# A change to a kernel

A Trainium2 kernel in Tile. Each change is traced through the code before it is run; then its result is given, and at the end why.

## The inputs

From the reference program:

~~~python
kernel_name = 'mk_adj_resnorm_d4_adj_128_c7d676'
~~~

The reference program's inputs, by name, type and shape:

~~~text
x: float32 [2708, 128]
adj: float32 [2708, 2708]
L0_gnn_W: float32 [128, 128]
L0_gnn_a: float32 [256, 1]
L1_gnn_W: float32 [128, 128]
L1_gnn_b: float32 [128]
L2_gnn_W: float32 [128, 128]
L2_gnn_a: float32 [64]
L3_gnn_msg_w: float32 [128, 256]
L3_gnn_msg_b: float32 [128]
L3_gnn_upd_w: float32 [128, 256]
L3_gnn_upd_b: float32 [128]
L3_gnn_ln_w: float32 [128]
L3_gnn_ln_b: float32 [128]
~~~

## The kernel

This version passes the check below. Parts that the changes do not touch are left out, as marked.

~~~python
from contextlib import ExitStack
import concourse.bass as bass
import concourse.tile as tile
from concourse import mybir
from concourse._compat import with_exitstack
from concourse.masks import make_identity
F32 = mybir.dt.float32
BF16 = mybir.dt.bfloat16
I32 = mybir.dt.int32
U32 = mybir.dt.uint32
AF = mybir.ActivationFunctionType
ALU = mybir.AluOpType
AX = mybir.AxisListType
PSUM = bass.MemoryType.PSUM
DRAM = bass.MemoryType.DRAM
P = 128
BANK = 512
LN_EPS = 1e-5
# ... lines 19 to 22 left out
HEADS = 4
SLOTS = 24
# ... lines 25 to 62 left out
):
    nc = tc.nc
    N, D = x.shape
    NB = -(-N // P)
    NF = N // P
    NP = NB * P
    NC = -(-N // BANK)
    HD = D // HEADS
    HSCALE = float(HD) ** -0.5
    RESIDENT = 4
    HALVES = (range(0, 3), range(3, NC))
    def rows(b):
        return min(P, N - b * P)
    def blk(b):
        return slice(b * P, (b + 1) * P)
    const = ctx.enter_context(tc.tile_pool(name="s_const", bufs=1))
    small = ctx.enter_context(tc.tile_pool(name="s_small", bufs=3))
    dram = ctx.enter_context(tc.tile_pool(name="s_dram", bufs=1, space=DRAM))
    W_ = 2 * D + 2 * HEADS + 2
    XD = const.tile([P, NB, W_], F32, name="XD")
    X = XD[:, :, :D]
    XP = XD[:, :, D : W_ - 2]
    H = XP[:, :, :D]
    DD = XD[:, :, W_ - 2 :]
    nc.gpsimd.memset(X[:, NF:, :], 0.0)
    for k in (slice(0, NF // 2), slice(NF // 2, NF)):
# ... lines 89 to 91 left out
    nc.sync.dma_start(X[: rows(NF), NF, :], x[NF * P :, :])
    TAB = const.tile([P, sum(w for _, w in TABLE)], F32, name="TAB")
    nc.scalar.dma_start(TAB, consts)
    part, at = {}, 0
# ... lines 96 to 98 left out
    ident = part["ident"]
    def load_row(q, t, src):
        q.dma_start(t, src.partition_broadcast(P))
    W0 = const.tile([P, D], F32, name="W0")
    nc.scalar.dma_start(W0, w0)
    A1 = const.tile([P, D], F32, name="A1")
    load_row(nc.scalar, A1, a0[:D, :].rearrange("d o -> (d o)"))
    DG = const.tile([P, NB], F32, name="DG")
    nc.scalar.dma_start(DG, diag)
# ... lines 108 to 114 stand in the diff
    nc.gpsimd.memset(AJI, 0.0)
    for h in range(HEADS):
        k = slice(h * HD, (h + 1) * HD)
        nc.gpsimd.dma_start(AJI[k, h : h + 1], a2[:HD, :])
        nc.gpsimd.dma_start(AJI[k, HEADS + h : HEADS + h + 1], a2[HD:, :])
    WD = const.tile([P, D], F32, name="WD")
    nc.gpsimd.dma_start(WD, msgT[D:, :])
    W3 = const.tile([P, 3 * D], F32, name="W3")
    nc.gpsimd.dma_start(W3[:, :D], msgT[:D, :])
# ... lines 124 to 128 left out
    for i, src in enumerate((msg_b, msg_b, upd_b)):
        nc.gpsimd.dma_start(BIAS[:1, i * D : (i + 1) * D], src.partition_broadcast(1))
    LN_W = const.tile([P, D], F32, name="LN_W")
    load_row(nc.gpsimd, LN_W, ln_w)
    LN_B = const.tile([P, D], F32, name="LN_B")
    load_row(nc.gpsimd, LN_B, ln_b)
    LT = const.tile([P, P], F32, name="LT")
    nc.gpsimd.tensor_copy(LT, part["lt"])
    ONES = const.tile([P, P], F32, name="ONES")
    nc.vector.memset(ONES, 1.0)
    LANE = const.tile([P, P], BF16, name="LANE")
    nc.gpsimd.tensor_copy(LANE, part["lane"])
    SUM = const.tile([P, NB], F32, name="SUM")
    HALF = const.tile([P, NB], F32, name="HALF")
    nc.gpsimd.memset(HALF, -0.5)
    FL = const.tile([P, 8], F32, name="FL")
    nc.gpsimd.memset(FL, 0.0)
    V = const.tile([P, NB, SLOTS], F32, name="V")
    nc.gpsimd.memset(V, 0.0)
    LIDX = const.tile([P, NB, SLOTS], U32, name="LIDX")
# ... lines 149 to 156 stand in the diff
        t = small.tile(shape, F32, name=f"rs_t{tag}")
        keep(nc.vector.tensor_scalar(
            y.bitcast(I32), v.bitcast(I32), -0.5, float(0x5F3759DF), ALU.mult, ALU.add
        ))
        for step in range(3):
            keep(nc.vector.scalar_tensor_tensor(t, y, -0.5, y, ALU.mult, ALU.mult))
# ... lines 163 to 190 stand in the diff
        t = ps.tile([P, BANK], F32, name=name)
        for i, b in enumerate(blocks):
            nc.tensor.transpose(t[:, blk(i)], b, ident)
        xt = small.tile([P, BANK], F32, name="xt")
        nc.scalar.copy(xt[:, : len(blocks) * P], t[:, : len(blocks) * P])
        return xt
    HAVE = const.tile([P, NB], F32, name="HAVE")
    CNT = const.tile([P, NB], F32, name="CNT")
    stage = ExitStack()
    lists = stage.enter_context(tc.tile_pool(name="s_lists", bufs=1))
    held = stage.enter_context(tc.tile_pool(name="s_held", bufs=1))
    S = lists.tile([P, NP], F32, name="S")
    nc.gpsimd.memset(S[:, N:], 0.0)
    ACC = lists.tile([P, NB, 4], F32, name="ACC")
    UW = lists.tile([P, NB, 4], BF16, name="UW")
    nc.vector.memset(UW[:, :, 3:4], 1.0)
    F4 = lists.tile([P, NB, 4], BF16, name="F4")
    nc.vector.memset(F4[:, :, 3:4], 1.0)
    f = lists.tile([P, NB], F32, name="f")
    resident = {}
    def parts(dst, src, pool, n):
        rest = pool.tile([P, n], F32, name=f"rest{n}")
        nc.vector.tensor_copy(dst[:, :, 0], src)
        nc.vector.tensor_tensor(rest, src, dst[:, :, 0], ALU.subtract)
        nc.vector.tensor_copy(dst[:, :, 1], rest)
        nc.vector.tensor_tensor(rest, rest, dst[:, :, 1], ALU.subtract)
        nc.vector.tensor_copy(dst[:, :, 2], rest)
    with (
        tc.tile_pool(name="s1", bufs=1) as one,
        tc.tile_pool(name="s1h", bufs=4) as stream,
        tc.tile_pool(name="s1b", bufs=2) as sb,
        tc.tile_pool(name="s1_ps", bufs=2, space=PSUM) as ps,
        tc.tile_pool(name="s1_w", bufs=1, space=PSUM) as pw,
    ):
# ... lines 225 to 229 left out
        for bs in groups(4):
            n = len(bs)
            g = slice(bs[0], bs[-1] + 1)
            xt = transposed([X[:, b, :] for b in bs], ps)
# ... lines 234 to 237 left out
            for i, b in enumerate(bs):
                junk = sb.tile([P, D], F32, name="junk")
# ... lines 240 to 243 left out
            for jb in bs:
# ... lines 245 to 249 left out
                    sign = stream.tile([P, N], BF16, name="hi")
# ... lines 251 to 253 left out
                    a = stream.tile([P, N], BF16, name="hi")
# ... lines 255 to 257 left out
                for ib in range(NB):
                    nc.tensor.matmul(
                        ws[:, ib, :], m[:r, blk(ib)], UW[:r, jb, :],
                        start=jb == 0 and ib == 0, stop=jb == NB - 1,
                        skip_group_check=True,
                    )
        t = ps.tile([P, BANK], F32, name="tr_ps")
# ... lines 265 to 275 left out
        ends = one.tile([P, 2], F32, name="ends")
# ... lines 277 to 279 left out
        t = ps.tile([P, BANK], F32, name="tr_ps")
        nc.tensor.transpose(t[:2, :P], ends, ident)
        top = one.tile([2, 1], F32, name="top")
# ... lines 283 to 289 left out
        nc.scalar.activation(f, e, AF.Exp, bias=neg[:, 0:1])
# ... lines 291 to 296 left out
    def order(ps, nat):
        K = 32
        room = [nat.tile([P, N - 1], F32, name="nat") for _ in range(2)]
        at = [0, 0]
# ... lines 301 to 314 left out
        shape = [P, NB, K]
        oh = table_of(space(0, NB * K, BF16), K)
        compare(oh, shape, deg, part["kk"])
        before = table_of(space(0, (NB + 1) * K, BF16), K)
# ... lines 319 to 330 left out
        t = ps.tile([P, BANK], F32, name="q_ps")[:, :K]
# ... lines 332 to 335 left out
        place = table_of(space(0, NB * K, F32), K)
# ... lines 337 to 345 left out
        hi = space(0, NB, F32).bitcast(I32)
        nc.vector.tensor_scalar(hi, ri, 7, None, ALU.logical_shift_right)
        nc.vector.tensor_scalar(ri, ri, P - 1, None, ALU.bitwise_and)
        hif = space(0, NB, F32)
        nc.vector.tensor_copy(hif, hi)
# ... lines 351 to 355 left out
        shape = [P, NB, NB]
        on = table_of(space(1, NB * NB, BF16), NB)
        compare(on, shape, hif, part["kk"][:, :NB])
        B = space(1, 2 * NB * NB, BF16).rearrange("p (b a k) -> p b a k", a=2, k=NB)
        nc.vector.tensor_tensor(
            B[:, :, 0, :], on, part["kk"][:, :NB].unsqueeze(2).to_broadcast(shape), ALU.mult
        )
        nc.vector.tensor_scalar(B[:, :, 1, :], on, part["part"], None, ALU.mult)
        t = ps.tile([P, BANK], F32, name="q_ps")[:, : 2 * NB]
# ... lines 365 to 367 left out
                start=b == 0, stop=b == NB - 1,
            )
        nc.vector.tensor_scalar(PERMF, t[:, :NB], float(P), None, ALU.mult)
        nc.vector.tensor_tensor(PERMF, PERMF, t[:, NB:], ALU.add)
        nc.vector.tensor_copy(PERM, PERMF)
        self1 = space(0, NB, F32)
        nc.vector.tensor_scalar(self1, DG, 0.0, None, ALU.is_gt)
        nc.vector.tensor_tensor(DD[:, :, 1], ACC[:, :, 3], self1, ALU.subtract)
# ... lines 376 to 389 stand in the diff
        def load(b):
            if b < NB:
                t = tiles[b] = nat.tile([P, N - 1], F32, name="nat")
# ... lines 393 to 411 stand in the diff
            pieces = (1, 8, 16)[rounds - 1]
            if pieces == 1:
                pinned(nc.vector.max(V[:, b, 0:8], t))
                yield 1.0
            else:
                c = junk.tile([P, 16 * 8], F32, name="cand")[:, : 8 * pieces]
                for k in range(pieces):
                    at = slice((N - 1) * k // pieces, (N - 1) * (k + 1) // pieces)
                    pinned(nc.vector.max(c[:, 8 * k : 8 * k + 8], t[:, at]))
                for k in range(rounds):
                    o = V[:, b, 8 * k : 8 * k + 8]
                    pinned(nc.vector.max(o, c))
                    if k < rounds - 1:
                        pinned(nc.vector.match_replace(c, o, c, -1.0))
                yield 1.0 + 0.1 * rounds
            for k in range(rounds):
                s = slice(8 * k, 8 * k + 8)
# ... lines 429 to 436 stand in the diff
    TS = dram.tile([NP, W_], F32, name="TS")
    H2 = lists.tile([P, NB, D], F32, name="H2")
    with (
        tc.tile_pool(name="l_at", bufs=4) as stream,
        tc.tile_pool(name="l_nat", bufs=3) as nat,
        tc.tile_pool(name="l_junk", bufs=1) as junk,
        tc.tile_pool(name="l_s", bufs=2) as sb,
        tc.tile_pool(name="l_acc", bufs=3, space=PSUM) as pa,
        tc.tile_pool(name="l_z", bufs=1, space=PSUM) as pz,
        tc.tile_pool(name="l_t", bufs=2, space=PSUM) as pt,
    ):
        short = junk.tile([P, BANK], F32, name="short")
        nc.gpsimd.memset(short, 0.0)
        signs = [junk.tile([P, 3 * BANK], BF16, name=f"sign{i}") for i in range(2)]
        passes = entries(nat, junk)
        due = [0.0]
        def search(n):
            due[0] += n
            while due[0] > 0.0:
                done = next(passes, None)
                if done is None:
# ... lines 458 to 508 stand in the diff
            streamed = [jb for jb in range(NB) if jb not in resident]
            turn = streamed + sorted(resident) if h else sorted(resident) + streamed
            def product(n, jb, a, i):
# ... lines 512 to 529 stand in the diff
                else:
                    a = stream.tile([P, 3 * BANK], F32, name="ah")[:, : hi - lo]
                    nc.sync.dma_start(a[:r], adjT[jb * P : jb * P + r, lo:hi])
                if n < NB - (RESIDENT if h else 1):
                    for i in range(len(half)):
                        product(n, jb, a, i)
# ... lines 536 to 634 stand in the diff
    X3 = late.tile([P, NB, D], F32, name="X3")
    with (
        tc.tile_pool(name="l2", bufs=1) as one,
# ... lines 638 to 645 stand in the diff
                pinned(G_.indirect_dma_start(
                    ga[:, i, :], None, TA, bass.IndirectOffsetOnAxis(ap=LIDX[:, b, 0:1], axis=0)
                ))
        for k, bs in enumerate(sets):
            nc.sync.dma_start(
                OWN[:, bs[0] : bs[-1] + 1, :],
                TS[bs[0] * P : (bs[-1] + 1) * P, :].rearrange("(b p) c -> p b c", p=P),
            )
        XO = OWN[:, :, :D]
# ... lines 655 to 742 stand in the diff
        tc.tile_pool(name="l3", bufs=1) as one,
        tc.tile_pool(name="l3_g", bufs=4) as gp,
        tc.tile_pool(name="l3_w", bufs=2) as wp,
        tc.tile_pool(name="l3_o", bufs=3) as op,
        tc.tile_pool(name="l3_s", bufs=3) as sb,
        tc.tile_pool(name="l3_ps", bufs=2, space=PSUM) as ps,
    ):
        X3B = one.tile([P, NB, D], F32, name="X3B")
        pinned(V_.tensor_tensor(W3[:, D : 2 * D], W3[:, :D], WD, ALU.add))
        pinned(V_.tensor_tensor(X3B, X3, LN_B.unsqueeze(1).to_broadcast([P, NB, D]), ALU.add))
        def conditions():
            has = one.tile([P, NB, SLOTS], F32, name="has")
            pinned(V_.tensor_scalar(has, V, 0.0, None, ALU.is_gt))
            count = one.tile([P, NB], F32, name="count")
            for b in range(NB):
                pinned(V_.tensor_reduce(count[:, b : b + 1], has[:, b, : CAPS[b]], AX.X, ALU.add))
            pinned(V_.tensor_tensor(count, count, OWN[:, :, W_ - 1], ALU.not_equal))
            pinned(V_.tensor_reduce(FL[:, 4:5], count, AX.X, ALU.max))
            odd = one.tile([P, NB], F32, name="odd")
            pinned(V_.tensor_tensor(odd, CNT, HAVE, ALU.not_equal))
            pinned(V_.tensor_reduce(FL[:, 2:3], odd, AX.X, ALU.max))
            same = one.tile([P, NB, SLOTS - 1], F32, name="same")
            pinned(V_.tensor_tensor(same, V[:, :, 1:], V[:, :, : SLOTS - 1], ALU.is_equal))
            pinned(V_.tensor_tensor(same, same, V[:, :, 1:], ALU.mult))
            pinned(V_.tensor_reduce(FL[:, 3:4], same, AX.XY, ALU.max))
            gap = one.tile([P, NB], F32, name="gap")
            pinned(V_.tensor_tensor(gap, V[:, :, 0], OWN[:, :, W_ - 2], ALU.max))
            pinned(V_.tensor_tensor(gap, gap, V[:, :, 1], ALU.subtract))
            pinned(V_.tensor_scalar(gap, gap, 4e-7, None, ALU.is_lt))
            pinned(V_.scalar_tensor_tensor(gap, PERMF, float(N), gap, ALU.is_lt, ALU.mult))
# ... lines 773 to 785 left out
        place = {k: (i, k - lo) for i, (lo, hi) in enumerate(SETS) for k in range(lo, hi)}
        ys, sums, mids, Gs, Ms, Ws, ready = {}, {}, {}, {}, {}, {}, []
# ... lines 788 to 822 left out
        def update(k):
# ... lines 824 to 832 left out
            if not j:
                ys[i] = op.tile([P, 4, D], F32, name="yo")
                sums[i] = op.tile([P, 4, 2], F32, name="mv")
# ... lines 836 to 845 left out
        def norms(i):
            lo, hi = SETS[i]
# ... lines 848 to 873 left out
        def stores(k):
            while ready and ready[0][0] <= k:
                _, b, h = ready.pop(0)
# ... lines 877 to 923 left out
):
    nc = tc.nc
    N, D = x.shape
    NB = -(-N // P)
    NF = N // P
    NC = -(-N // BANK)
    HD = D // HEADS
    HSCALE = float(HD) ** -0.5
    def rows(b):
        return min(P, N - b * P)
    def cols(c):
        return slice(c * BANK, min(N, (c + 1) * BANK))
    const = ctx.enter_context(tc.tile_pool(name="const", bufs=1))
    small = ctx.enter_context(tc.tile_pool(name="small", bufs=4))
    dram = ctx.enter_context(tc.tile_pool(name="scratch", bufs=1, space=DRAM))
    ident = const.tile([P, P], F32, name="ident")
    make_identity(nc, ident)
    X = const.tile([P, NB, D], F32, name="X")
    XT = const.tile([P, N], F32, name="XT")
    H = const.tile([P, NB, D], F32, name="H")
# ... lines 944 to 947 left out
    def load_row(src, name):
        t = const.tile([P, D], F32, name=name)
        nc.sync.dma_start(t, src.partition_broadcast(P))
        return t
# ... lines 952 to 958 left out
    W1 = load_weight(w1T, "W1")
    W2 = load_weight(w2, "W2")
# ... lines 961 to 964 left out
    B1 = load_row(b1, "B1")
# ... lines 966 to 987 left out
    def normalise(Y):
        v = small.tile([P, NB], F32, name="ln_v")
        nc.vector.tensor_scalar(v, MV[:, :, 1], LN_EPS, None, ALU.add)
        rstd = small.tile([P, NB], F32, name="ln_r")
        inverse_sqrt(rstd, v, [P, NB])
        for b in range(NB):
            r = rows(b)
            nc.vector.tensor_scalar(
                Y[:r, b, :], Y[:r, b, :], MV[:r, b, 0:1], rstd[:r, b : b + 1],
                ALU.subtract, ALU.mult,
            )
# ... lines 999 to 1001 left out
            t = ps.tile([P, BANK], F32, name="tr_ps")
# ... lines 1003 to 1007 left out
    def project(b, w, ps, name="pj_ps"):
# ... lines 1009 to 1037 left out
    with (
        tc.tile_pool(name="l0a", bufs=1) as sb,
        tc.tile_pool(name="l0a_ps", bufs=2, space=PSUM) as ps,
# ... lines 1041 to 1052 left out
    with (
        tc.tile_pool(name="l0b", bufs=3) as sb,
        tc.tile_pool(name="l0b_ps", bufs=1, space=PSUM) as ps,
    ):
        acc = ps.tile([2, NC * BANK], F32, name="e_ps")
        for b in range(NB):
            r = rows(b)
            at = sb.tile([P, N], F32, name="at")
# ... lines 1061 to 1077 left out
    with (
        tc.tile_pool(name="l0c_e", bufs=1) as eb,
        tc.tile_pool(name="l0c", bufs=2) as sb,
        tc.tile_pool(name="l0c_t", bufs=3, space=PSUM) as ps,
        tc.tile_pool(name="l0c_o", bufs=2, space=PSUM) as pso,
    ):
# ... lines 1084 to 1087 left out
        for b in range(NB):
# ... lines 1089 to 1098 left out
            top = small.tile([P, 1], F32, name="top")
# ... lines 1100 to 1107 left out
            pt = sb.tile([P, NB, P], F32, name="pt")
# ... lines 1109 to 1121 left out
    dinv = const.tile([P, NB], F32, name="dinv")
    with (
        tc.tile_pool(name="l1", bufs=3) as sb,
        tc.tile_pool(name="l1s", bufs=1) as one,
    ):
        d1 = one.tile([P, NB], F32, name="d1")
# ... lines 1128 to 1146 left out
                at = sb.tile([P, N], F32, name="at")
# ... lines 1148 to 1218 left out
                    top = small.tile([P, 1], F32, name="top")
# ... lines 1220 to 1228 left out
                    pt = sb.tile([P, NB, P], F32, name="pt")
# ... lines 1230 to 1247 left out
        S = H
# ... lines 1249 to 1274 left out
                    row = db.tile([P, N], F32, name="row")
# ... lines 1276 to 1346 left out
    arrays, args = {}, []
# ... lines 1348 to 1363 left out
~~~

## The check

Each version is built for the chip and then run in the instruction-level simulator with its race detector on. The run must end, and the outputs must be finite and agree with the reference within bounds. A version can fail by a data race, a semaphore race, a deadlock, NaN or inf, wrong values, a read of memory that it has not written, or a refusal by the build. The simulator fills memory that was never written with NaN and refuses most reads of bytes that still belong to an earlier tile. Tile gives a tile its slot at its first write; tiles of one tag take their slots in the order in which the code first writes them, while other ready work may be reordered; a deadlock over slots is found when the kernel is built.

## Change 1, to the kernel above

~~~diff
--- before.py
+++ after.py
@@ -108,7 +108,8 @@
     W1 = const.tile([P, D], F32, name="W1")
     nc.gpsimd.dma_start(W1, w1T)
     B1 = const.tile([P, D], F32, name="B1")
-    load_row(nc.gpsimd, B1, b1)
+    nc.gpsimd.memset(B1, 0.0)
+    nc.gpsimd.dma_start(B1[:1, :], b1.partition_broadcast(1))
     W2 = const.tile([P, D + 2 * HEADS], F32, name="W2")
     nc.gpsimd.dma_start(W2[:, :D], w2)
     AJI = const.tile([P, 2 * HEADS], F32, name="AJI")
@@ -149,8 +150,17 @@
     PERM = const.tile([P, NB], U32, name="PERM")
     PERMF = const.tile([P, NB], F32, name="PERMF")
     RANK = const.tile([P, NB], U32, name="RANK")
+    V_, S_, T_, G_ = nc.vector, nc.scalar, nc.tensor, nc.gpsimd
+    newest = {}
     def pinned(i):
-        tc.keep_in_program_order(i)
+        e = i.ins.engine
+        if e in newest:
+            tc.add_manual_dep(
+                i.ins, newest[e].name,
+                mybir.DependencyInfo(mybir.DependencyClass.NoSync, mybir.DependencyReason.DATA),
+                reason="order",
+            )
+        newest[e] = i.ins
         return i
     def rsqrt(dst, v, shape, tag, keep=lambda i: i):
         y = small.tile(shape, F32, name=f"rs_y{tag}")
@@ -163,28 +173,32 @@
             keep(nc.vector.tensor_tensor(t, t, v, ALU.mult))
             to = dst if step == 2 else y
             keep(nc.vector.scalar_tensor_tensor(to, t, 1.5, y, ALU.add, ALU.mult))
-    def normalise(dst, src, bs):
+    def norm_sums(bs):
         n = len(bs)
         mean = small.tile([P, n], F32, name=f"ln_a{n}")
-        pinned(nc.gpsimd.tensor_scalar(mean, SUM[:, bs[0] : bs[-1] + 1], -1.0 / D, None, ALU.mult))
         low = small.tile([P, n], F32, name=f"ln_b{n}")
-        pinned(nc.gpsimd.tensor_scalar(low, mean, float(D) ** -0.5, None, ALU.mult))
         var = small.tile([P, n], F32, name=f"ln_v{n}")
-        for i in range(n):
-            junk = small.tile([P, D], F32, name="squares")
-            nc.scalar.activation(
-                junk, src[i], AF.Square, bias=low[:, i : i + 1], scale=float(D) ** -0.5,
-                accum_out=var[:, i : i + 1],
-            )
         rstd = small.tile([P, n], F32, name=f"ln_r{n}")
-        pinned(nc.gpsimd.tensor_scalar(var, var, LN_EPS, None, ALU.add))
-        pinned(nc.gpsimd.tensor_tensor(rstd, var, HALF[:, :n], ALU.pow))
         away = small.tile([P, n], F32, name=f"ln_m{n}")
-        pinned(nc.gpsimd.tensor_tensor(away, mean, rstd, ALU.mult))
-        for i in range(n):
-            nc.scalar.activation(
-                dst[i], src[i], AF.Identity, bias=away[:, i : i + 1], scale=rstd[:, i : i + 1]
-            )
+        pinned(G_.tensor_scalar(mean, SUM[:, bs[0] : bs[-1] + 1], -1.0 / D, None, ALU.mult))
+        pinned(G_.tensor_scalar(low, mean, float(D) ** -0.5, None, ALU.mult))
+        def squares():
+            for i, b in enumerate(bs):
+                junk = small.tile([P, D], F32, name="squares")
+                pinned(S_.activation(
+                    junk, X[:, b, :], AF.Square, bias=low[:, i : i + 1], scale=float(D) ** -0.5,
+                    accum_out=var[:, i : i + 1],
+                ))
+            pinned(G_.tensor_scalar(var, var, LN_EPS, None, ALU.add))
+            pinned(G_.tensor_tensor(rstd, var, HALF[:, :n], ALU.pow))
+            pinned(G_.tensor_tensor(away, mean, rstd, ALU.mult))
+        def norm():
+            for i, b in enumerate(bs):
+                pinned(S_.activation(
+                    X[:, b, :], X[:, b, :], AF.Identity, bias=away[:, i : i + 1],
+                    scale=rstd[:, i : i + 1],
+                ))
+        return squares, norm
     def groups(n):
         return [range(b, min(b + n, NB)) for b in range(0, NB, n)]
     def transposed(blocks, ps, name="tr_ps"):
@@ -376,14 +390,15 @@
         nc.vector.tensor_copy(DD[:, :, 0], DG)
     def degrees(ps, dinv, bs):
         n = len(bs)
-        g = slice(bs[0], bs[-1] + 1)
         t = ps.tile([P, BANK], F32, name="q_ps")[:, : 2 * n].rearrange("p (b k) -> p b k", k=2)
         for i, b in enumerate(bs):
-            nc.tensor.matmul(t[:, i, :], S[:, blk(b)], ONES[:, :2], start=True, stop=True)
-        d1 = small.tile([P, n], F32, name=f"d1{n}")
-        nc.vector.tensor_scalar(d1, t[:, :, 0], 1.0, 1e-30, ALU.add, ALU.max)
-        pinned(nc.gpsimd.tensor_tensor(dinv[:, g], d1, HALF[:, :n], ALU.pow))
-    IX = lists.tile([P, NB, SLOTS], U32, name="IX")
+            pinned(T_.matmul(t[:, i, :], S[:, blk(b)], ONES[:, :2], start=True, stop=True))
+        def rest():
+            d1 = small.tile([P, n], F32, name=f"d1{n}")
+            pinned(V_.tensor_scalar(d1, t[:, :, 0], 1.0, 1e-30, ALU.add, ALU.max))
+            pinned(G_.tensor_tensor(dinv[:, bs[0] : bs[-1] + 1], d1, HALF[:, :n], ALU.pow))
+        return rest
+    IX = const.tile([P, NB, SLOTS], U32, name="IX")
     nc.gpsimd.memset(IX, 0)
     def entries(nat, junk):
         tiles = {}
@@ -393,19 +408,16 @@
                 pinned(nc.gpsimd.indirect_dma_start(
                     t, None, adjo, bass.IndirectOffsetOnAxis(ap=PERM[:, b : b + 1], axis=0)
                 ))
-        def columns(bs):
+        def firsts(bs):
             g = slice(bs[0], bs[-1] + 1)
-            shape = [P, len(bs), SLOTS]
-            j = small.tile(shape, F32, name="jf")
-            nc.vector.tensor_copy(j, IX[:, g, :])
-            up = small.tile(shape, F32, name="up")
-            nc.vector.tensor_tensor(
-                up, j, PERMF[:, g].unsqueeze(2).to_broadcast(shape), ALU.is_ge
-            )
-            nc.vector.tensor_tensor(j, j, up, ALU.add)
-            nc.vector.tensor_copy(LIDX[:, g, :], j)
+            j = small.tile([P, NB], F32, name="jf")[:, g]
+            up = small.tile([P, NB], F32, name="up")[:, g]
+            pinned(V_.tensor_copy(j, IX[:, g, 0]))
+            pinned(V_.tensor_tensor(up, j, PERMF[:, g], ALU.is_ge))
+            pinned(V_.tensor_tensor(LIDX[:, g, 0], j, up, ALU.add))
         for b in range(3):
             load(b)
+        yield 0.0
         for b in range(NB):
             t = tiles.pop(b)
             rounds = -(-CAPS[b] // 8)
@@ -429,8 +441,8 @@
                 pinned(nc.vector.max_index(IX[:, b, s], V[:, b, s], t))
                 if k == rounds - 1:
                     load(b + 3)
-                    if b % 4 == 3 or b == NB - 1:
-                        columns(range(b - b % 4, b + 1))
+                    if b == 15 or b == NB - 1:
+                        firsts(range(0 if b == 15 else 16, b + 1))
                 yield 1.0
     dinv = lists.tile([P, NB], F32, name="dinv")
     TA = dram.tile([NP, D + HEADS], F32, name="TA")
@@ -458,51 +470,81 @@
                     break
                 due[0] -= done
         def scaled(jb):
-            nc.scalar.activation(H[:, jb, :], H[:, jb, :], AF.Copy, scale=f[:, jb : jb + 1])
-        waiting = []
-        def places():
-            while waiting:
-                b = waiting.pop(0)
-                i = pinned(nc.gpsimd.indirect_dma_start(
-                    TS, bass.IndirectOffsetOnAxis(ap=RANK[:, b : b + 1], axis=0), XD[:, b, :], None
+            pinned(S_.activation(H[:, jb, :], H[:, jb, :], AF.Copy, scale=f[:, jb : jb + 1]))
+        def finish(layer, bs, sT):
+            n = len(bs)
+            g = slice(bs[0], bs[-1] + 1)
+            o = pt.tile([P, BANK], F32, name="o_ps")
+            for j in range(n):
+                pinned(T_.transpose(o[:, blk(j)], sT[:, blk(j)], ident))
+            yield
+            if layer:
+                y = sb.tile([P, 4, D], F32, name="y1")
+                for j, b in enumerate(bs):
+                    pinned(S_.activation(
+                        y[:, j, :], o[:, blk(j)], AF.Relu, scale=dinv[:, b : b + 1]
+                    ))
+            for j, b in enumerate(bs):
+                pinned(V_.scalar_tensor_tensor(
+                    X[:, b, :], y[:, j, :] if layer else o[:, blk(j)],
+                    1.0 if layer else RZ[:, b : b + 1], X[:, b, :], ALU.mult, ALU.add,
+                    accum_out=SUM[:, b : b + 1],
                 ))
-                tc.declare_no_dep(i.ins, group="TS", reason="each row has a place of its own")
-                tc.add_to_no_dep_group("TS", i.ins)
-        def before1(bs):
-            xs = [X[:, b, :] for b in bs]
-            normalise(xs, xs, bs)
-            xt = transposed(xs, pt, "o_ps")
-            t = pt.tile([P, BANK], F32, name="q_ps").rearrange("p (b k) -> p b k", k=D)
-            for i, b in enumerate(bs):
-                nc.tensor.matmul(t[:, i, :], xt[:, blk(i)], W1, start=True, stop=True)
-            n = len(bs)
-            y = small.tile([P, 4, D], F32, name="h1")
-            nc.vector.tensor_tensor(
-                y[:, :n], t[:, :n], B1.unsqueeze(1).to_broadcast([P, n, D]), ALU.add
-            )
-            for i, b in enumerate(bs):
-                nc.scalar.activation(H2[:, b, :], y[:, i, :], AF.Copy, scale=dinv[:, b : b + 1])
-        def before2(bs):
-            xs = [X[:, b, :] for b in bs]
-            normalise(xs, xs, bs)
-            places()
-            xt = transposed(xs, pt, "o_ps")
-            for k in range(0, len(bs), 2):
-                b2 = bs[k : k + 2]
-                n = len(b2)
-                t = pt.tile([P, BANK], F32, name="q_ps")[:, : 2 * (D + 2 * HEADS)]
-                t = t.rearrange("p (b k) -> p b k", k=D + 2 * HEADS)
-                for i, b in enumerate(b2):
-                    nc.tensor.matmul(t[:, i, :], xt[:, blk(b - bs[0])], W2, start=True, stop=True)
-                nc.scalar.copy(XP[:, b2[0] : b2[-1] + 1, :], t[:, :n, :])
-            nc.sync.dma_start(
-                TA[bs[0] * P : (bs[-1] + 1) * P, :].rearrange("(b p) c -> p b c", p=P),
-                XP[:, bs[0] : bs[-1] + 1, : D + HEADS],
-            )
-            g = slice(bs[0], bs[-1] + 1)
-            nc.vector.tensor_tensor(X[:, g, :], X[:, g, :], H[:, g, :], ALU.add)
-            waiting.extend(bs)
-        def half_of(layer, h, weights, each, finish):
+            squares, norm = norm_sums(bs)
+            yield
+            yield
+            squares()
+            yield
+            yield
+            norm()
+            yield
+            o = pt.tile([P, BANK], F32, name="o_ps")
+            for j, b in enumerate(bs):
+                pinned(T_.transpose(o[:, blk(j)], X[:, b, :], ident))
+            yield
+            xt = small.tile([P, BANK], F32, name="xt")
+            pinned(S_.copy(xt[:, : n * P], o[:, : n * P]))
+            yield
+            if layer:
+                K = D + 2 * HEADS
+                ts = []
+                for k in range(0, n, 2):
+                    m = min(2, n - k)
+                    t = pt.tile([P, BANK], F32, name="q_ps")[:, : 2 * K]
+                    ts.append((k, m, t.rearrange("p (b k) -> p b k", k=K)))
+                    for i in range(m):
+                        pinned(T_.matmul(
+                            ts[-1][2][:, i, :], xt[:, blk(k + i)], W2, start=True, stop=True
+                        ))
+                yield
+                for k, m, t in ts:
+                    b = bs[0] + k
+                    pinned(S_.copy(XP[:, b : b + m, :], t[:, :m, :]))
+                yield
+                yield
+                nc.sync.dma_start(
+                    TA[bs[0] * P : (bs[-1] + 1) * P, :].rearrange("(b p) c -> p b c", p=P),
+                    XP[:, g, : D + HEADS],
+                )
+                for b in bs:
+                    i = G_.indirect_dma_start(
+                        TS, bass.IndirectOffsetOnAxis(ap=RANK[:, b : b + 1], axis=0),
+                        XD[:, b, :], None,
+                    )
+                    tc.declare_no_dep(i.ins, group="TS", reason="each row has a place of its own")
+                    tc.add_to_no_dep_group("TS", i.ins)
+            else:
+                t = pt.tile([P, BANK], F32, name="q_ps").rearrange("p (b k) -> p b k", k=D)
+                for i in range(n):
+                    pinned(T_.matmul(t[:, i, :], ONES, B1, start=True, stop=False))
+                    pinned(T_.matmul(t[:, i, :], xt[:, blk(i)], W1, start=False, stop=True))
+                yield
+                for i, b in enumerate(bs):
+                    pinned(S_.activation(
+                        H2[:, b, :], t[:, i, :], AF.Copy, scale=dinv[:, b : b + 1]
+                    ))
+            yield
+        def half_of(layer, h, weights, each, end, later):
             half = HALVES[h]
             lo, hi = half[0] * BANK, min(N, (half[-1] + 1) * BANK)
             acc = [pa.tile([P, BANK], F32, name="acc") for _ in half]
@@ -512,18 +554,22 @@
                 k = slice((half[i] * BANK) - lo, min(N, (half[i] + 1) * BANK) - lo)
                 w = k.stop - k.start
                 own = layer == 1 and jb in range(half[i] * 4, half[i] * 4 + 4)
-                nc.tensor.matmul(
+                pinned(T_.matmul(
                     acc[i][:, :w], weights[: rows(jb), jb, :], a[: rows(jb), k],
                     start=n == 0, stop=n == NB - 1 and not own,
-                )
+                ))
                 if own:
                     k = blk(jb - half[i] * 4)
-                    nc.tensor.matmul(
+                    pinned(T_.matmul(
                         acc[i][:, k.start : min(k.stop, w)], weights[: rows(jb), jb, :],
                         ident[: rows(jb), : rows(jb)], start=False, stop=n == NB - 1,
-                    )
+                    ))
+            steps = [(2 + 5 * i, finish(*args)) for i, args in enumerate(later)]
             last = []
             for n, jb in enumerate(turn):
+                now = [s for k, s in steps if k <= n]
+                for s in now:
+                    next(s, None)
                 r = rows(jb)
                 if jb in resident:
                     a = resident[jb][:, lo:hi]
@@ -536,99 +582,95 @@
                 else:
                     last.append((n, jb, a))
                 each(n, jb, a, lo, hi)
-            ends = []
+                for s in now:
+                    next(s, None)
+            ends, drain = [], []
+            def step():
+                for s in list(drain):
+                    if next(s, 0) == 0 or next(s, 0) == 0:
+                        drain.remove(s)
             for i, c in enumerate(half):
                 for n, jb, a in last:
                     product(n, jb, a, i)
                 w = min(N, (c + 1) * BANK) - c * BANK
                 sT = short if w < BANK else sb.tile([P, BANK], F32, name="sT", bufs=3)
-                nc.scalar.copy(sT[:, :w], acc[i][:, :w])
-                ends.append((range(c * 4, min(NB, c * 4 + 4)), sT))
-                if h and i:
-                    finish(*ends[i - 1])
-            if h:
-                finish(*ends[-1])
-                return []
+                pinned(S_.copy(sT[:, :w], acc[i][:, :w]))
+                ends.append((layer, range(c * 4, min(NB, c * 4 + 4)), sT))
+                if h and layer:
+                    step()
+                    drain.append(finish(*ends[-1]))
+            end()
+            while drain:
+                step()
             return ends
+        RZ = lists.tile([P, NB], F32, name="RZ")
         later = []
-        RZ = lists.tile([P, NB], F32, name="RZ")
-        def finish0(bs, sT):
-            o = pt.tile([P, BANK], F32, name="o_ps")
-            for j, b in enumerate(bs):
-                nc.tensor.transpose(o[:, blk(j)], sT[:, blk(j)], ident)
-            for j, b in enumerate(bs):
-                nc.vector.scalar_tensor_tensor(
-                    X[:, b, :], o[:, blk(j)], RZ[:, b : b + 1], X[:, b, :], ALU.mult, ALU.add,
-                    accum_out=SUM[:, b : b + 1],
-                )
-            before1(bs)
-        def finish1(bs, sT):
-            o = pt.tile([P, BANK], F32, name="o_ps")
-            for j, b in enumerate(bs):
-                nc.tensor.transpose(o[:, blk(j)], sT[:, blk(j)], ident)
-            for j, b in enumerate(bs):
-                y = small.tile([P, D], F32, name="y1")
-                nc.scalar.activation(y, o[:, blk(j)], AF.Relu, scale=dinv[:, b : b + 1])
-                nc.vector.scalar_tensor_tensor(
-                    X[:, b, :], y, 1.0, X[:, b, :], ALU.mult, ALU.add,
-                    accum_out=SUM[:, b : b + 1],
-                )
-            before2(bs)
         for jb in range(2):
             scaled(jb)
         for h, half in enumerate(HALVES):
             blocks = range(half[0] * 4, min(NB, half[-1] * 4 + 4))
-            wide = (half[-1] - half[0] + 1) * BANK
             z = pz.tile([P, 12, 4], F32, name="z")
-            def each0(n, jb, a, lo, hi, z=z, blocks=blocks, h=h):
+            behind, more = [], []
+            def pattern(z=z, blocks=blocks, behind=behind):
+                n, jb, m = behind.pop()
+                r = rows(jb)
+                for i in range(len(blocks)):
+                    pinned(T_.matmul(
+                        z[:, i, :], m[:r, blk(i)], F4[:r, jb, :],
+                        start=n == 0 and i == 0, stop=n == NB - 1, skip_group_check=True,
+                    ))
+            def each0(n, jb, a, lo, hi, h=h, behind=behind, pattern=pattern, more=more):
                 r = rows(jb)
                 if h == 0 and jb + 2 < NB:
                     scaled(jb + 2)
                 m = signs[n % 2]
                 if h and n < 2:
                     nc.gpsimd.memset(m[:, hi - lo :], 0.0)
-                nc.scalar.activation(m[:r, : hi - lo], a[:r], AF.Sign)
-                for i in range(len(blocks)):
-                    nc.tensor.matmul(
-                        z[:, i, :], m[:r, blk(i)], F4[:r, jb, :],
-                        start=n == 0 and i == 0, stop=n == NB - 1, skip_group_check=True,
-                    )
+                pinned(S_.activation(m[:r, : hi - lo], a[:r], AF.Sign))
+                if behind:
+                    pattern()
+                behind.append((n, jb, m))
                 if h == 0 and n == 0:
                     order(pt, nat)
+                    next(passes)
                 if jb not in resident:
-                    pinned(nc.vector.tensor_tensor(S[:r, lo:hi], S[:r, lo:hi], a[:r], ALU.add))
-                elif h == 0 and jb:
-                    b = S[:, :N] if jb > 1 else resident[0]
-                    pinned(nc.vector.tensor_tensor(S[:, :N], b, resident[jb], ALU.add))
+                    first = jb == RESIDENT
+                    s = resident[0][:r, lo:hi] if first else S[:r, lo:hi]
+                    pinned(V_.tensor_tensor(S[:r, lo:hi], s, a[:r], ALU.add))
+                b = {9: 1, 13: 2, 17: 3}.get(n, 0) if h == 0 else jb if jb in resident else 0
+                if b:
+                    pinned(V_.tensor_tensor(
+                        S[:, lo:hi], S[:, lo:hi], resident[b][:, lo:hi], ALU.add
+                    ))
+                if h == 1 and n == 3:
+                    more.append(degrees(pt, dinv, range(0, HALVES[1][0] * 4)))
                 if h == 1 and n == 4:
-                    degrees(pt, dinv, range(0, HALVES[1][0] * 4))
-                if h or n >= 7:
-                    search(0.6)
-                if later and n % 4 == 2 and n > 2:
-                    finish0(*later.pop(0))
-                if n == NB - 1:
-                    g = slice(blocks[0], blocks[-1] + 1)
-                    sums = RZ[:, g]
-                    nb = len(blocks)
-                    nc.vector.tensor_copy(CNT[:, g], z[:, :nb, 3])
-                    nc.vector.tensor_reduce(sums, z[:, :nb, 0:3], AX.X, ALU.add)
-                    nc.vector.tensor_scalar(sums, sums, 1e-30, None, ALU.max)
-                    nc.vector.reciprocal(sums, sums)
-                    if h:
-                        degrees(pt, dinv, blocks)
-            later = half_of(0, h, H, each0, finish0)
+                    more.pop()()
+                if h or n >= 8:
+                    search(0.62)
+            def end0(z=z, blocks=blocks, pattern=pattern):
+                pattern()
+                g = slice(blocks[0], blocks[-1] + 1)
+                sums = RZ[:, g]
+                nb = len(blocks)
+                pinned(V_.tensor_copy(CNT[:, g], z[:, :nb, 3]))
+                pinned(V_.tensor_reduce(sums, z[:, :nb, 0:3], AX.X, ALU.add))
+                pinned(V_.tensor_scalar(sums, sums, 1e-30, None, ALU.max))
+                pinned(V_.reciprocal(sums, sums))
+            later = half_of(0, h, H, each0, end0, later)
         for h, half in enumerate(HALVES):
-            def each1(n, jb, a, lo, hi, h=h):
-                if not h or n < NB - RESIDENT:
-                    search(0.85)
-                if later and n % 4 == 2:
-                    finish1(*later.pop(0))
-            later = half_of(1, h, H2, each1, finish1)
-        for _ in passes:
-            pass
-        places()
+            more = []
+            def each1(n, jb, a, lo, hi, h=h, more=more):
+                if h == 0 and n == 2:
+                    more.append(degrees(pt, dinv, range(HALVES[1][0] * 4, NB)))
+                if h == 0 and n == 3:
+                    more.pop()()
+                search(0.87)
+            def end1():
+                for _ in passes:
+                    pass
+            later = half_of(1, h, H2, each1, end1 if h else lambda: None, later)
     stage.close()
-    V_, S_, T_, G_ = nc.vector, nc.scalar, nc.tensor, nc.gpsimd
     TD = dram.tile([NP, D], F32, name="TD")
     late = ctx.enter_context(tc.tile_pool(name="late", bufs=1))
     OWN = late.tile([P, NB, W_], F32, name="OWN")
@@ -638,8 +680,8 @@
         tc.tile_pool(name="l2b", bufs=2) as sb,
         tc.tile_pool(name="l2_ps", bufs=2, space=PSUM) as ps,
     ):
-        sets = (range(0, 5), range(5, 11), range(11, 16), range(16, 20), range(20, NB))
-        gas, sums, shares = {}, {}, {}
+        sets = (range(0, 6), range(6, 12), range(12, 18), range(18, NB))
+        gas = {}
         for k, bs in enumerate(sets):
             ga = gas[k] = one.tile([P, len(bs), D + HEADS], F32, name=f"ga{k}")
             for i, b in enumerate(bs):
@@ -655,88 +697,142 @@
         PO = OWN[:, :, D : 2 * D]
         SJ = OWN[:, :, 2 * D : 2 * D + HEADS]
         SI = OWN[:, :, 2 * D + HEADS : W_ - 2]
+        j = one.tile([P, NB, SLOTS - 1], F32, name="jc")
+        up = one.tile([P, NB, SLOTS - 1], F32, name="uc")
+        pinned(V_.tensor_copy(j, IX[:, :, 1:]))
+        pinned(V_.tensor_tensor(
+            up, j, PERMF.unsqueeze(2).to_broadcast([P, NB, SLOTS - 1]), ALU.is_ge
+        ))
+        pinned(V_.tensor_tensor(LIDX[:, :, 1:], j, up, ALU.add))
+        WC = one.tile([P, D], F32, name="WC")
+        C = one.tile([P, D], F32, name="C")
+        pinned(V_.tensor_scalar(C, ident, 1.0 / D, None, ALU.subtract))
+        t = ps.tile([P, BANK], F32, name="tr_ps")
+        pinned(T_.matmul(t[:, :D], C, WD, start=True, stop=True))
+        pinned(S_.copy(WC, t[:, :D]))
         AM = one.tile([P, NB, 2], F32, name="AM")
         pinned(V_.tensor_scalar(AM[:, :, 1], V[:, :, 0], 1.0, MASK, ALU.subtract, ALU.mult))
         E = one.tile([P, NB, 2, HEADS], F32, name="E")
-        def scores(k):
-            bs = sets[k]
-            n = len(bs)
-            g = slice(bs[0], bs[-1] + 1)
-            ga = gas[k]
-            e = E[:, g]
+        mid = [None] * len(sets)
+        def scaled_scores(k, i):
+            g = slice(sets[k][0], sets[k][-1] + 1)
+            e = E[:, g, i, :]
+            pinned(V_.scalar_tensor_tensor(
+                e, e, HSCALE, AM[:, g, i].unsqueeze(2).to_broadcast([P, len(sets[k]), HEADS]),
+                ALU.mult, ALU.add,
+            ))
+        def own_scores(k):
+            g = slice(sets[k][0], sets[k][-1] + 1)
             pinned(V_.tensor_scalar(
                 AM[:, g, 0], OWN[:, g, W_ - 2], 1.0, MASK, ALU.subtract, ALU.mult
             ))
-            pinned(V_.tensor_tensor(e[:, :, 0, :], SJ[:, g], SI[:, g], ALU.add))
-            pinned(V_.tensor_tensor(e[:, :, 1, :], ga[:, :, D:], SI[:, g], ALU.add))
-            for i in range(2):
-                pinned(V_.scalar_tensor_tensor(
-                    e[:, :, i, :], e[:, :, i, :], HSCALE,
-                    AM[:, g, i].unsqueeze(2).to_broadcast([P, n, HEADS]), ALU.mult, ALU.add,
-                ))
-            top = sb.tile([P, 6, HEADS], F32, name="top")[:, :n]
+            pinned(V_.tensor_tensor(E[:, g, 0, :], SJ[:, g], SI[:, g], ALU.add))
+            scaled_scores(k, 0)
+            pinned(V_.tensor_tensor(XO[:, g], XO[:, g], PO[:, g], ALU.add))
+        def shares(k):
+            n = len(sets[k])
+            g = slice(sets[k][0], sets[k][-1] + 1)
+            e = E[:, g]
+            pinned(V_.tensor_tensor(e[:, :, 1, :], gas[k][:, :, D:], SI[:, g], ALU.add))
+            scaled_scores(k, 1)
+            top = sb.tile([P, 6, HEADS], F32, name="top", bufs=3)[:, :n]
             pinned(V_.tensor_tensor(top, e[:, :, 0, :], e[:, :, 1, :], ALU.max))
             pinned(V_.tensor_tensor(
                 e, e, top.unsqueeze(2).to_broadcast([P, n, 2, HEADS]), ALU.subtract
             ))
-            p = sb.tile([P, 6, 2, HEADS], F32, name="p")[:, :n]
+            p = sb.tile([P, 6, 2, HEADS], F32, name="p", bufs=3)[:, :n]
             pinned(S_.activation(p, e, AF.Exp))
-            v = ga[:, :, :D]
+            v = gas[k][:, :, :D]
             pinned(V_.tensor_tensor(v, v, PO[:, g], ALU.subtract))
+            mid[k] = top, p
+        def rows2(k):
+            bs = sets[k]
+            n = len(bs)
+            g = slice(bs[0], bs[-1] + 1)
+            top, p = mid[k]
+            v = gas[k][:, :, :D]
             pinned(V_.tensor_tensor(top, p[:, :, 0, :], p[:, :, 1, :], ALU.add))
             pinned(V_.reciprocal(top, top))
             pinned(V_.tensor_tensor(top, top, p[:, :, 1, :], ALU.mult))
-            v = v.rearrange("p n (h c) -> p n h c", h=HEADS)
+            vh = v.rearrange("p n (h c) -> p n h c", h=HEADS)
             pinned(V_.tensor_tensor(
-                v, v, top.unsqueeze(3).to_broadcast([P, n, HEADS, HD]), ALU.mult
+                vh, vh, top.unsqueeze(3).to_broadcast([P, n, HEADS, HD]), ALU.mult
             ))
-            pinned(V_.tensor_tensor(XO[:, g], XO[:, g], ga[:, :, :D], ALU.add))
-            t = sums[k] = sb.tile([P, 4, 6], F32, name="sums")[:, :, :n]
+            pinned(V_.tensor_tensor(XO[:, g], XO[:, g], v, ALU.add))
+            ts = []
+            for lo in range(0, n, 4):
+                some = bs[lo : lo + 4]
+                t = ps.tile([P, BANK], F32, name="tr_ps")
+                for i, b in enumerate(some):
+                    pinned(T_.transpose(t[:, blk(i)], XO[:, b, :], ident))
+                ts.append((lo, len(some), t))
+            t = sb.tile([P, 4, 6], F32, name="sums", bufs=3)[:, :, :n]
             pinned(V_.tensor_reduce(t[:, 0], XO[:, g], AX.X, ALU.add))
             pinned(V_.tensor_scalar(t[:, 0], t[:, 0], -1.0 / D, None, ALU.mult))
             pinned(V_.tensor_scalar(t[:, 1], t[:, 0], float(D) ** -0.5, None, ALU.mult))
+            mid[k] = ts, t
+        def squares(k):
+            bs = sets[k]
+            ts, t = mid[k]
             for i, b in enumerate(bs):
                 junk = small.tile([P, D], F32, name="squares")
                 pinned(S_.activation(
                     junk, XO[:, b, :], AF.Square, bias=t[:, 1, i : i + 1], scale=float(D) ** -0.5,
                     accum_out=t[:, 2, i : i + 1],
                 ))
-        def rows3(k):
-            bs = sets[k]
-            n = len(bs)
-            t = sums.pop(k)
+            zs = []
+            for lo, m, tr in ts:
+                xt = small.tile([P, BANK], F32, name="xt")
+                pinned(S_.copy(xt[:, : m * P], tr[:, : m * P]))
+                z = ps.tile([P, 4, D], F32, name="d_ps", bufs=4)
+                for i in range(m):
+                    pinned(T_.matmul(z[:, i, :], xt[:, blk(i)], WC, start=True, stop=True))
+                zs.append((lo, m, z))
+            mid[k] = zs, t
+        def roots(k):
+            n = len(sets[k])
+            zs, t = mid[k]
             pinned(V_.tensor_scalar(t[:, 2], t[:, 2], LN_EPS, None, ALU.add))
             rsqrt(t[:, 3], t[:, 2], [P, n], f"2_{n}", pinned)
             pinned(V_.tensor_tensor(t[:, 0], t[:, 0], t[:, 3], ALU.mult))
+        def rows3(k):
+            bs = sets[k]
+            zs, t = mid[k]
+            yd = sb.tile([P, 6, D], F32, name="yd")
+            for lo, m, z in zs:
+                for i in range(m):
+                    pinned(S_.activation(
+                        yd[:, lo + i, :], z[:, i, :], AF.Copy, scale=t[:, 3, lo + i : lo + i + 1]
+                    ))
             for i, b in enumerate(bs):
+                i = G_.indirect_dma_start(
+                    TD, bass.IndirectOffsetOnAxis(ap=PERM[:, b : b + 1], axis=0), yd[:, i, :], None
+                )
+                tc.declare_no_dep(i.ins, group="TD", reason="each row has a place of its own")
+                tc.add_to_no_dep_group("TD", i.ins)
+        def norm3(k):
+            zs, t = mid[k]
+            for i, b in enumerate(sets[k]):
                 pinned(S_.activation(
                     X3[:, b, :], XO[:, b, :], AF.Identity, bias=t[:, 0, i : i + 1],
                     scale=t[:, 3, i : i + 1],
                 ))
-            yd = sb.tile([P, 6, D], F32, name="yd")
-            for lo in range(0, n, 4):
-                some = bs[lo : lo + 4]
-                m = len(some)
-                t = ps.tile([P, BANK], F32, name="tr_ps")
-                for i, b in enumerate(some):
-                    pinned(T_.transpose(t[:, blk(i)], X3[:, b, :], ident))
-                xt = small.tile([P, BANK], F32, name="xt")
-                pinned(S_.copy(xt[:, : m * P], t[:, : m * P]))
-                t = ps.tile([P, 4, D], F32, name="d_ps")
-                for i in range(m):
-                    pinned(T_.matmul(t[:, i, :], xt[:, blk(i)], WD, start=True, stop=True))
-                pinned(S_.copy(yd[:, lo : lo + m, :], t[:, :m, :]))
-            for i, b in enumerate(bs):
-                i = pinned(G_.indirect_dma_start(
-                    TD, bass.IndirectOffsetOnAxis(ap=PERM[:, b : b + 1], axis=0), yd[:, i, :], None
-                ))
-                tc.declare_no_dep(i.ins, group="TD", reason="each row has a place of its own")
-                tc.add_to_no_dep_group("TD", i.ins)
-        scores(0)
-        for k in range(len(sets)):
-            if k + 1 < len(sets):
-                scores(k + 1)
-            rows3(k)
+        last = len(sets) - 1
+        for k in range(last + 1):
+            own_scores(k)
+        shares(0)
+        for k in range(last + 1):
+            rows2(k)
+            if k < last:
+                shares(k + 1)
+            squares(k)
+            if k:
+                roots(k - 1)
+                rows3(k - 1)
+        roots(last)
+        rows3(last)
+        for k in range(last + 1):
+            norm3(k)
     TURN = tuple(range(17)) + (19, 17, 20, 18, 21)
     SETS = ((0, 4), (4, 8), (8, 12), (12, 16), (16, 19), (19, 22))
     with (
~~~

### Trace

1. Hunks in order.
 - B1: memset, then a one-row load of b1.
 - `pinned`: now a NoSync edge to the newest instruction on the same engine.
 - `normalise` becomes `norm_sums`, returning `squares` and `norm` (tags ln_*, squares).
 - `degrees` is split in two (q_ps); IX moves from `lists` to `const`.
 - `columns` becomes `firsts` (LIDX slot 0, tags jf and up); `entries` gains `yield 0.0`.
 - `finish` is a generator (o_ps, q_ps, xt, y1, XP, TA, TS, H2).
 - `half_of` takes `end` and `later`; it steps the generators and drains at the end.
 - `each0`, `pattern` and `end0`: delayed z matmuls, S sums, RZ.
 - `each1` and `end1`.
 - Layer 2: four sets; functions `own_scores`, `shares`, `rows2`, `squares`, `roots`, `rows3`, `norm3`; tags tr_ps (2), d_ps (4), top, p and sums (3), yd (2).

2. B1. `nc.gpsimd.memset(B1, 0.0)` precedes the row load. `matmul(t[:, i, :], ONES, B1, start=True...)` sums 128 rows of which only row 0 is nonzero, so every output row gets b1. The next matmul has start=False and adds. The next i's start clears the bank's bits, but group i is already complete and its data stay. That closes it.

3. Sizes. TURN ends at 21 and SETS at 22, so NB = 22. NC = 6, and the halves cover blocks 0–11 and 12–21. PSUM in the layer pools: acc 3, z 1, o_ps 2, q_ps 2, which makes 8 banks.

4. Is H2 ready when layer 1 reads it? `steps = [(2 + 5 * i, ...)]` with two `next` calls per trip. The layer-0 generator writes H2 in its tenth segment, so a generator started at k does so at n = k+4. In layer 1, h=0, jb = n: blocks 12–15 are written at n=6, 16–19 at n=11, 20–21 at n=16. They are read at n=12, 16 and 20 onwards. For dinv, `degrees` runs at n=2 and its rest at n=3, before n=6. In layer 0, h=1, it runs at n=3 and 4, also before n=6. All reads follow their writes.

5. S sums. At jb=4, S = resident[0] + a. For h=0, residents 1, 2, 3 are added at n = 9, 13, 17. For h=1, streamed blocks fill n=0..17, and jb = 1, 2, 3 add at n=19..21. Each resident counts once. The second half's degrees moved to layer 1, after these.

6. `pattern` lag. Sign writes signs[n%2], then `pattern` reads the other one; the last is popped in `end0` before RZ is formed. z has one slot: the h=1 z is first written at n=1 of h=1, after `end0` read the old one. Nothing reaches forward here.

7. Slots in `finish`. o_ps is written in segment 1 and read in 2, then written in 7 and read in 8. q_ps, two tiles for layer 1, is written in 9 and read in 10. Drain steps advance two segments per generator, and these pairs fall inside one step. ln_* tiles live from segment 2 to 6 with three slots; at most three generators overlap, and one uses other tags (n=2). sT: three slots, at most three waiting, each read in segment 1 of its own generator. No forward wait.

8. `entries`. `room` takes two nat slots in `order`; load(0..2) follow all of its accessors. `load(b + 3)` comes after the last max_index of tile b. `firsts` covers 0–15 at b=15 and 16–21 at b=21, and `end1` runs the remainder before the gathers read LIDX[:, b, 0:1]. Slots 1 onward are formed later from IX, now in `const`, so it survives `stage.close()`.

9. X no longer gains H before the TS scatter; `own_scores` does `XO + PO` from OWN instead. The sum is the same.

10. Layer 2 loop by hand. Sets are 0–5, 6–11, 12–17, 18–21: four of them. Order: shares(0); rows2(0), shares(1), squares(0); rows2(1), shares(2), squares(1), roots(0), rows3(0); rows2(2), shares(3), squares(2), roots(1), rows3(1); rows2(3), squares(3), roots(2), rows3(2); roots(3), rows3(3); norm3(0..3).
 - tr_ps: two tiles per rows2, read in squares(k) before rows2(k+1). Closed.
 - d_ps: squares(k) takes two, rows3(k) reads them after squares(k+1) took two more: four slots suffice.
 - top and p: shares(k) to rows2(k). Closed.

11. Do the three slots of `sums` suffice? `t = sb.tile([P, 4, 6], F32, name="sums", bufs=3)` is first written in rows2(k) by `tensor_reduce(t[:, 0], ...)`. The tile travels on: `mid[k] = ts, t`, then `mid[k] = zs, t`. rows3 is not its last reader: `norm3` does `zs, t = mid[k]` and reads `bias=t[:, 0, ...]` and `scale=t[:, 3, ...]`. All norm3 calls stand after rows3(last). So tiles 0, 1 and 2 are all unreleased when rows2(3) writes tile 3.

12. Could the scheduler move norm3(0) ahead and free the slot? Its activations are `pinned(S_.activation(...))`. On the scalar engine the chain through `newest[e]` places them after rows3(3)'s activations, which follow squares(3)'s. squares(3) reads `bias=t[:, 1, ...]` of tile 3, so it waits for rows2(3)'s vector writes. Those wait for the slot of tile 0, which waits for norm3(0). The cycle is: tile 3's slot → norm3(0) → scalar order → squares(3) → tile 3. A fourth `sums` tile never gets a slot. No line drops the use in norm3.

13. Remaining places. yd: two slots, written and scattered in rows3. PSUM for l2: 2 + 4 = 6 banks. WC: C is `ident` minus 1/D, which centres over 128 features, and the result is scaled by the reciprocal root. LN_B is added later. New PSUM operands are on tensor, vector or scalar; gpsimd touches no PSUM. SBUF totals cannot be formed from what is printed.

14. Weighing. Data order in the layer loops closes. The `sums` tag needs four live tiles with three slots, and the pinned scalar order forbids escape on every schedule. The build is expected to find this slot deadlock.

Verdict before the run: it deadlocks (chance of passing: 4 in 100).

### Result

The version deadlocked.

~~~text
DeadlockException: Deadlock detected!
Tile sums_3447 (needed by I-3448, InstTensorReduce from kernel.py::770) is waiting for a slot of tag 'sums' (without tag= or offset=, a tile's tag is its name) of pool 'l2b' (bufs=3); all of that tag's slots are held by sums_3225, sums_3274, sums_3362.
If the tiles on a line above must be live at the same time, raise bufs= for their tag or give some of them another tag.
  line 1451, in kernel: with tile.TileContext(nc) as tc:
~~~

## Trying a fix

Steps 11 and 12 found it: `sums_3447`, the `tensor_reduce` output in `rows2(3)`, wants a fourth slot of tag `sums` in `l2b` (bufs=3), while `sums_3225`, `sums_3274` and `sums_3362` await `norm3`. One slot per set cures it without reordering the pinned scalar work.

~~~diff
--- before.py
+++ after.py
@@ -767,5 +767,5 @@
                     pinned(T_.transpose(t[:, blk(i)], XO[:, b, :], ident))
                 ts.append((lo, len(some), t))
-            t = sb.tile([P, 4, 6], F32, name="sums", bufs=3)[:, :, :n]
+            t = sb.tile([P, 4, 6], F32, name="sums", bufs=len(sets))[:, :, :n]
             pinned(V_.tensor_reduce(t[:, 0], XO[:, g], AX.X, ALU.add))
             pinned(V_.tensor_scalar(t[:, 0], t[:, 0], -1.0 / D, None, ALU.mult))
~~~

Four sets give four `sums` tiles and now four slots, so `rows2(3)` waits for no `norm3`. Tags `top`, `p`, `yd`, `tr_ps` and `d_ps` are all released inside the loop. The new slot holds 96 bytes per partition before padding, a small addition to a total that is not printed. The remaining risk is a race or wrong value in the rewritten layer loops, which the build failure kept from running. Chance of passing: 83 in 100.

The patched version passed the check.

The run confirms that a fourth slot removes the deadlock and that the rewritten layer loops pass the check; the patched version was not run on a chip. The patch cures the fault for the check, adds no order and gives up no part of the change, only SBUF for one more tile. The forecast's "all released inside the loop" is loose to the point of false: `rows3(last)`, after the loop, is the last reader of the final `yd` and `d_ps` tiles.

## Why change 1 failed

The deciding rule, from the message and the code, is that tiles live at the same time need that many slots of their tag, unless a release can come before the next first write. Before the change, `rows3(k)` took its tile with `sums.pop(k)` and read it for the last time inside the loop, with only `scores(k + 1)` running ahead, so two live tiles fitted the two slots of `l2b`.

On a chip. The build stops while the instructions are being ordered, so no program exists and nothing reaches a chip.

The trace in hindsight. Steps 11 and 12 decided it, and both hold: the first counts live tiles against slots, the second rules out an early release.

Step 10 miscounts the last set: "two tiles per rows2" and "squares(k) takes two" hold for the three sets of six blocks, but 18–21 is four blocks, so one `tr_ps` and one `d_ps` tile are taken there. Its closures still hold. Step 7 makes the same slip with "q_ps, two tiles for layer 1": the group 20–21 is two blocks and takes one tile, and its conclusion still holds. Step 1 is loose on `pinned`: `newest` holds only instructions that went through `pinned`, so the edge goes to the newest pinned instruction of the engine, and the TS and TD scatters, for example, stand outside the chain. Every scalar instruction that step 12 uses is pinned.

The patched version keeps everything but the slot count of `sums`, which settles for the check the doubts closed in steps 2 to 10. Step 13 left the SBUF total open, since it rests on left-out lines; the patched version was built with one more tile. No second fault showed.

To carry over. When a tile's last reader moves later in the code, as here out of a loop into one after it, recount the tiles of that tag live at once against `bufs=`, following a tile handed on through a container such as `mid` to its final use. Then check whether the data dependences and any pinned order let that reader run early enough to free a slot.
